# A change to a kernel

A Trainium2 kernel in raw Bass. Each change is traced through the code before it is run; then its result is given, and at the end why.

## The inputs

From the reference program:

~~~python
kernel_name = 'mk_conv_attn_hybrid_d4_conv_nchw512_r4_b388df'
~~~

The reference program's inputs, by name, type and shape:

~~~text
x: float32 [16, 128, 16, 16]
L0_conv_wq_r: float32 [128]
L0_conv_wv_r: float32 [64, 128]
L0_conv_w_up: float32 [128, 64]
L0_conv_wq_l: float32 [64, 128]
L0_conv_wv_l: float32 [64, 128]
L1_conv_W_fc: float32 [384, 128]
L1_conv_b_fc: float32 [384]
L1_conv_W_last: float32 [128, 128]
L1_conv_b_last: float32 [128]
L2_attn_Wq: float32 [128, 128]
L2_attn_Wk: float32 [128, 128]
L2_attn_Wv: float32 [128, 128]
L2_attn_Wo: float32 [128, 128]
L2_ffn_gate_weight: float32 [16, 128]
L2_ffn_w1: float32 [16, 512, 128]
L2_ffn_w2: float32 [16, 128, 512]
L3_attn_Wq: float32 [128, 128]
L3_attn_Wk: float32 [128, 128]
L3_attn_Wv: float32 [128, 128]
L3_attn_Wo: float32 [128, 128]
L3_attn_bo: float32 [128]
L3_ffn_Ws: float32 [128, 8]
L3_ffn_bs: float32 [8]
L3_ffn_W1: float32 [8, 128, 512]
L3_ffn_b1: float32 [8, 512]
L3_ffn_W2: float32 [8, 512, 128]
L3_ffn_b2: float32 [8, 128]
~~~

## The kernel

This version passes the check below. Parts that the changes do not touch are left out, as marked.

~~~python
import concourse.bass as bass
from concourse import mybir
from contextlib import ExitStack, contextmanager
FP32 = mybir.dt.float32
FP32R = mybir.dt.float32r
BF16 = mybir.dt.bfloat16
INT32 = mybir.dt.int32
UINT32 = mybir.dt.uint32
ALU = mybir.AluOpType
ACT = mybir.ActivationFunctionType
AX = mybir.AxisListType
C = 128
IMAGES, N = 16, 256
TOKENS = IMAGES * N
TILES = TOKENS // 128
H, D = 8, 16
# ... lines 17 to 21 left out
E2, K2 = 16, 2
E3, K3 = 8, 1
GN_EPS, LN_EPS, LINEAR_EPS = 1e-5, 1e-5, 0.001
# ... lines 25 to 28 left out
S2, S3 = slot_tiles(E2, K2), slot_tiles(E3, K3)
@contextmanager
def stage(nc, name):
    taken = []
    with ExitStack() as ctx:
        def sb(n, shape, dt=FP32):
            return ctx.enter_context(nc.sbuf_tensor(f"{name}_{n}", shape, dt))
        def sem(n):
            taken.append(ctx.enter_context(nc.semaphore(f"{name}_{n}")))
            return taken[-1]
        yield sb, sem
        with nc.Block() as block:
            @block.gpsimd
            def _(pool):
                for s in taken:
                    pool.sem_clear(s)
def link_on(engine, sem):
    count = [0]
    def link(instruction):
        count[0] += 1
        instruction.then_inc(sem, 1)
        engine.wait_ge(sem, count[0])
    return link
def spatial_gate(nc, x, x_in, w, xf, tokens, consts, ps):
    with stage(nc, "gate") as (sb, sem):
        xn = sb("xn", [128, IMAGES, N])
        stats = sb("stats", [128, IMAGES, 6])
        small = sb("small", [128, 12, IMAGES])
        mean, dev, square, spread, rstd, peak, total, pooled, gate, summed, vw, halves = (
            small[:, i, :] for i in range(12))
        group_mean = sb("group_mean", [128, IMAGES])
        prob = sb("prob", [128, 2, 2, N])
# ... lines 61 to 74 left out
        stats_ready = sem("stats_ready")
        mean_ready = sem("mean_ready")
        grouped = sem("grouped")
        spread_ready = sem("spread_ready")
# ... lines 79 to 83 left out
        prob_ready = sem("prob_ready")
# ... lines 85 to 97 left out
        tokens_ready = sem("tokens_ready")
        chained = sem("chained")
        with nc.Block() as block:
# ... lines 101 to 131 left out
                nc.tensor.transpose(ps[0:C2, 4, 0:IMAGES], q_small[:], consts["ident"][0:IMAGES, 0:IMAGES])\
# ... lines 133 to 210 left out
            def _(dve):
# ... lines 212 to 257 left out
                dve.wait_ge(prob_ready, IMAGES // 2)
                dve.wait_ge(pooled_part, IMAGES // 2)
                link(nc.vector.reciprocal(peak, total))
                nc.vector.tensor_tensor(pooled, pooled, peak, ALU.mult).then_inc(pooled_ready, 1)
# ... lines 262 to 265 left out
                nc.vector.tensor_tensor(summed, summed, gate, ALU.mult).then_inc(small_on_dve, 1)
# ... lines 267 to 271 left out
                nc.vector.tensor_scalar(q_small[:], q_exp[:], q_one[:, 2:3], None, ALU.mult).then_inc(small_on_dve, 1)
# ... lines 273 to 283 left out
                for m in range(IMAGES // 2):
# ... lines 285 to 287 left out
                    for a in range(2):
                        b = 2 * m + a
                        last = nc.vector.scalar_tensor_tensor(out=gated[:, m % 2, a, :], in0=xn[:, b, :],
                                                              scalar=gate[:, b:b + 1], in1=place[:, m % 2, a, :],
                                                              op0=ALU.mult, op1=ALU.mult)
                    last.then_inc(gated_ready, 1)
# ... lines 294 to 321 stand in the diff
        query_ready = sem("query_ready")
        even_ready = sem("even_ready")
        odd_ready = sem("odd_ready")
# ... lines 325 to 331 left out
        maxT_ready = sem("maxT_ready")
        key_scored = sem("key_scored")
        prob_ready = sem("prob_ready")
        causal_kept = sem("causal_kept")
        masked = sem("masked")
# ... lines 337 to 339 left out
        recip_ready = sem("recip_ready")
        normed_ready = sem("normed_ready")
        normed_turned = sem("normed_turned")
# ... lines 343 to 350 stand in the diff
            @block.gpsimd
            def _(pool):
                nc.gpsimd.memset(parts[:].bitcast(FP32), 0.0).then_inc(zeros_set, 1)
# ... lines 354 to 398 stand in the diff
                    t = s - LAG
                    first, second = [], []
                    if s < SLOTS:
                        n, m = s // 4, s % 4
                        if m == 0:
                            pe.wait_ge(query_ready, n + 1)
# ... lines 405 to 411 stand in the diff
                            pe.wait_ge(maxT_ready, t // 4 + 1)
                        if t >= 1:
                            pe.wait_ge(prob_ready, t)
                    def by_query(i, piece):
                        n, m = s // 4, s % 4
                        groups, odd = tiles(m)
# ... lines 418 to 425 stand in the diff
                        rows = slice(32 * groups[i], 32 * groups[i] + 32)
                        b, from_, width, at = block
                        nc.tensor.matmul(ps[:, KEY_SCORE + i, at:at + width], pick[rows, odd, :],
                                         maxT[rows, n % 2, from_:from_ + width], start=True, stop=False)
                    def by_key(i, block):
                        n, m = t // 4, t % 4
                        groups, odd = tiles(m)
                        rows = slice(32 * groups[i], 32 * groups[i] + 32)
                        b, from_, width, at = block
# ... lines 435 to 440 stand in the diff
                                less_maximum(i, blocks[r])
                        for i in range(2):
                            if s < SLOTS:
# ... lines 444 to 450 left out
                def mask_scores(s, columns):
                    if s >= 1:
                        pe.wait_ge(max_ready, s)
                    for i in range(2):
                        for c in range(0, 128, columns):
                            nc.tensor.matmul(ps[c:c + columns, SCORE + i, 0:384], window_mask[:, 0:128][:, c:c + columns],
                                             window_mask[:, 128:512], start=True, stop=False)
# ... lines 458 to 463 left out
                def weigh(n, g):
                    if g == 0:
# ... lines 466 to 484 stand in the diff
                                                     heads[:, g, a, :], ident)
                    mm.then_inc(heads_turned, 1)
                def turn_normed(n):
                    pe.wait_ge(normed_ready, 2 * n + 2)
                    for a in range(2):
                        mm = nc.tensor.transpose(ps[:, TURN, a * 128:(a + 1) * 128], normed[:, a], ident)
# ... lines 491 to 507 stand in the diff
                    if j == 0:
                        if runs(n - 1):
# ... lines 510 to 515 stand in the diff
                        weigh(n - 2, 1)
# ... lines 517 to 529 stand in the diff
                def take_query(n):
# ... lines 531 to 543 stand in the diff
                    act.wait_ge(max_turned, n + 1)
                    if n >= 2:
                        act.wait_ge(key_scored, 8 * (n - 1))
                    nc.scalar.activation(maxT[:, n % 2, :], ps[:, MISC, 0:N], ACT.Copy).then_inc(maxT_ready, 1)
                def exponential(t):
# ... lines 549 to 555 stand in the diff
                    if n >= 1:
                        act.wait_ge(heads_turned, n)
                    nc.scalar.activation(heads[:].rearrange("p g a n -> p (g a n)"), ps[:, HEADS, :],
                                         ACT.Copy).then_inc(heads_ready, 1)
                def take_normed(n):
                    act.wait_ge(normed_turned, n + 1)
                    if n >= 1:
# ... lines 563 to 572 stand in the diff
                        if runs(n - 1):
# ... lines 574 to 590 stand in the diff
                    dve.wait_ge(v_projected, n + 1)
                    if n == 0:
                        dve.wait_ge(zeros_set, 3)
                    if n >= 2:
                        dve.wait_ge(weighted, 2 * n - 2)
# ... lines 596 to 602 stand in the diff
                                out, got, v_bias[:].rearrange("p (r g d) -> p g r d", g=2, d=D), ALU.add)
                    last.then_inc(vaug_ready, 1)
# ... lines 605 to 611 stand in the diff
                                                   axis=AX.X, op=ALU.max, negate=True)
                    last.then_inc(max_ready, 1)
                def split_max(n):
                    dve.wait_ge(max_ready, 4 * n + 4)
                    if n == 0:
                        dve.wait_ge(zeros_set, 1)
# ... lines 618 to 625 left out
                def normalise(n):
# ... lines 627 to 633 left out
                    for a in range(2):
                        nc.vector.tensor_tensor(
                            normed[:, a].rearrange("p (r g d) -> p g r d", g=2, d=D), turned[:, :, a, :, 0:16],
                            recip[:].rearrange("p (g a r) -> p g a r", g=2, a=2)[:, :, a, :, None]
# ... lines 638 to 664 stand in the diff
              "linear": None}[mode]
    blocks = {"softmax": [(0, 0, 256, 0), (1, 0, 256, 256)], "window": [(0, 0, 192, 0), (1, 128, 128, 192)],
              "linear": [(0, 0, 256, 0), (1, 128, 128, 256)]}[mode]
    WIDE = sum(m for _, _, m, _ in blocks)
    ROOM = 384 if mode == "window" else WIDE
    LAG = 6
    with stage(nc, mode) as (sb, sem):
# ... lines 672 to 677 left out
        prob = sb("prob", [128, H, ROOM])
        heads = sb("heads", [128, 2, 2, 128])
        recip = sb("recip", [128, 2, 2, 4])
        normed = sb("normed", [128, 2, 2, 4, 16])
# ... lines 682 to 691 left out
        spread = sem("spread")
# ... lines 693 to 696 left out
        zeros_set = sem("zeros_set")
        bias_added = sem("bias_added")
# ... lines 699 to 703 left out
        maxT_ready = sem("maxT_ready")
        key_scored = sem("key_scored")
        prob_ready = sem("prob_ready")
        causal_kept = sem("causal_kept")
        masked = sem("masked")
# ... lines 709 to 712 left out
        normed_ready = sem("normed_ready")
# ... lines 714 to 716 left out
        tokens_ready = sem("tokens_ready")
        SCORE, KEY_SCORE, HEADS, MISC = 2, 4, 6, 7
        VALUES, OUTPUT = (MISC, MISC) if softmax else (2, 3)
# ... lines 720 to 750 left out
        def runs(n):
            return not isinstance(n, int) or 0 <= n < IMAGES
# ... lines 753 to 769 left out
                def keep_window(n, u, k):
                    pool.wait_ge(prob_ready, 8 * n + k + 1)
                    both = prob[:, k - 1:k + 1, :].rearrange("p h (b n) -> p h b n", b=2)
                    causal, window = both[:, :, :, 0:128], both[:, :, :, 64:192]
                    nc.gpsimd.affine_select(out=causal, in_=causal, pattern=[[0, 2], [0, 2], [1, 128]], base=0,
                                            channel_multiplier=-1, compare_op=ALU.is_ge, fill=0.0)\
                        .then_inc(causal_kept, 1)
                    pool.wait_ge(causal_kept, 4 * n + k // 2 + 1)
                    nc.gpsimd.affine_select(out=window, in_=window, pattern=[[0, 2], [0, 2], [-1, 128]], base=-1,
                                            channel_multiplier=1, compare_op=ALU.is_ge, fill=0.0)\
                        .then_inc(masked, 1)
# ... lines 781 to 806 left out
                        mm = nc.tensor.matmul(ps[:, u, i * N:(i + 1) * N], w["qk"][:, i, :],
                                              src[:, bass.ds(n * N, N)],
                                              start=True, stop=True)
# ... lines 810 to 1007 left out
                def take_heads(n):
                    act.wait_ge(weighted, 2 * n + 2)
                    if after(n, 1):
                        act.wait_ge(heads_turned, n)
                    nc.scalar.activation(heads[:].rearrange("p g a n -> p (g a n)"), ps[:, HEADS, :],
                                         ACT.Copy).then_inc(heads_ready, 1)
                def take_normed(n):
                    act.wait_ge(normed_turned, n + 1)
                    if after(n, 1):
                        act.wait_ge(out_projected, n)
                    nc.scalar.activation(normedT[:].rearrange("p a n -> p (a n)"), ps[:, MISC, 0:N],
                                         ACT.Copy).then_inc(normedT_ready, 1)
# ... lines 1020 to 1073 left out
                def take_values(n, u):
                    dve.wait_ge(v_projected, n + 1)
                    if not after(n, 1):
                        dve.wait_ge(zeros_set, 3 if softmax else 2)
                    if after(n, 2):
                        dve.wait_ge(weighted, 2 * n - 2)
                    for a in range(2):
                        out = vaug[:, u, a, :, 0:16]
                        got = ps[:, VALUES, a * 128:(a + 1) * 128].rearrange("p (h d) -> p h d", d=D)
                        if v_bias is None:
                            last = nc.vector.tensor_copy(out, got)
                        else:
                            last = nc.vector.tensor_tensor(out, got, v_bias[:].rearrange("p (h d) -> p h d", d=D),
                                                           ALU.add)
                    last.then_inc(vaug_ready, 1)
# ... lines 1089 to 1140 left out
                def add_out(n):
                    dve.wait_ge(out_projected, n + 1)
                    if o_bias is not None and not after(n, 1):
                        dve.wait_ge(bias_added, TILES // 8)
                    at = tokens[:, bass.ds(2 * n, 2), :]
                    nc.vector.tensor_tensor(at, at, ps[:, OUTPUT, 0:N].rearrange("p (a c) -> p a c", a=2),
                                            ALU.add).then_inc(tokens_ready, 1)
# ... lines 1148 to 1175 left out
def layer_norm(nc, name, tokens, normed, xf, ident, ps, gate=None):
    CHUNK = 8 if gate is None else 4
    CHUNKS = TILES // CHUNK
    with stage(nc, name) as (sb, sem):
        stats = sb("stats", [128, TILES, 6])
        small = sb("small", [128, 8, TILES])
        mean, dev, square, rest, var, std, rstd, shift = (small[:, i, :] for i in range(8))
# ... lines 1183 to 1185 left out
            sem(n) for n in ("stats_ready", "mean_ready", "var_ready", "std_ready", "scale_ready", "act_normed",
                             "dve_normed", "turned", "taken", "logits_ready"))
# ... lines 1188 to 1190 left out
        with nc.Block() as block:
# ... lines 1192 to 1232 left out
            def _(act):
# ... lines 1234 to 1243 left out
                for c in range(CHUNKS + 1):
                    if c < CHUNKS:
# ... lines 1246 to 1248 left out
                        for t in range(c * CHUNK + 1, (c + 1) * CHUNK, 2):
                            last = nc.scalar.activation(normed[:, t, :], tokens[:, t, :], ACT.Identity,
                                                        bias=shift[:, t:t + 1], scale=rstd[:, t:t + 1])
                        last.then_inc(act_normed, 1)
# ... lines 1253 to 1255 left out
            def _(pe):
                def logits(c):
                    pe.wait_ge(taken, c + 1)
                    experts = gate.shape[1]
# ... lines 1260 to 1264 left out
                for c in range(CHUNKS):
                    pe.wait_ge(act_normed, c + 1)
                    pe.wait_ge(dve_normed, c + 1)
                    if c >= 2:
                        pe.wait_ge(taken, c - 1)
# ... lines 1270 to 1277 left out
def turn_experts(nc, raw, turned, arrived, ident, ps):
    def parts(stage_sem):
        transposed, taken = stage_sem("w1_turned"), stage_sem("w1_taken")
        def tensor(pe):
            pe.wait_ge(arrived, 32)
            for e in range(E2):
                if e >= 4:
                    pe.wait_ge(taken, e - 3)
# ... lines 1286 to 1288 left out
        def scalar(act):
            for e in range(E2):
                act.wait_ge(transposed, e + 1)
# ... lines 1292 to 1302 stand in the diff
        running = [sb(f"running{i}", wide) for i in range(2)]
        top = sb("top", [128, taken, TILES])
        first = sb("first", [128, TILES])
# ... lines 1306 to 1311 left out
        width = slots.shape[1]
# ... lines 1313 to 1325 left out
        with nc.Block() as block:
# ... lines 1327 to 1330 left out
                nc.tensor.matmul(ps[:, 0, 0:TILES * experts], consts["before"][:], flat, start=True,
                                 stop=True).then_inc(counted, 1)
# ... lines 1333 to 1347 left out
            def _(sp):
                sp.wait_ge(zero_set, 2 if width > C else 1)
# ... lines 1350 to 1352 left out
                sp.wait_ge(cleared, tiles // 4 * 16)
            @block.gpsimd
            def _(pool):
# ... lines 1356 to 1358 left out
                pool.wait_ge(cleared, tiles // 4 * 16)
                for k in range(taken):
                    pool.wait_ge(placed, k + 1)
                    for t in range(TILES):
                        nc.gpsimd.indirect_dma_start(
                            out=slots[:, :], out_offset=bass.IndirectOffsetOnAxis(ap=position[:, k, t:t + 1], axis=0),
                            in_=normed[:, t, :], in_offset=None, bounds_check=tiles * 128 - 1).then_inc(scattered, 16)
                pool.wait_ge(scattered, 16 * taken * TILES)
            @block.vector
# ... lines 1368 to 1376 stand in the diff
                for k in range(taken):
                    link(nc.vector.tensor_reduce(out=top[:, k, :], in_=work[:], axis=AX.X, op=ALU.max))
                    link(nc.vector.tensor_tensor(scratch[:], work[:], over(top[:, k, :, None]), ALU.is_equal))
# ... lines 1380 to 1393 left out
                if taken == 2:
                    nc.vector.tensor_tensor(select[:], chosen[0][:], chosen[1][:], ALU.add).then_inc(chosen_ready, 1)
                    nc.vector.tensor_tensor(first[:], top[:, 1, :], top[:, 0, :], ALU.subtract).then_inc(gap_ready, 1)
# ... lines 1397 to 1469 left out
        at = s * 128 if isinstance(s, int) else sp.snap(s * 128)
# ... lines 1471 to 1500 left out
        mm = nc.tensor.matmul(ps[:, bank + r % 2, c * 128:(c + 1) * 128], own[:, r % ring, c * 128:(c + 1) * 128],
                              xT[:, r % 4, :], start=True, stop=True)
    mm.then_inc(up_done, 1)
def expert_sums(nc, slots, tile_expert, w1T, partial, consts, ps):
    with stage(nc, "sums") as (sb, sem):
# ... lines 1506 to 1512 left out
        TURN, UP = 0, 2
# ... lines 1514 to 1562 left out
def mix_means(nc, partial, tile_choice, w2, inverse, weight, tokens, consts, ps):
    PARTS = TILES * E2 // 128
    PER = 128 // E2
# ... lines 1566 to 1569 left out
        spread = sb("spread", [128, PER, C])
# ... lines 1571 to 1575 left out
        turned, weightT_ready, means_ready, means_turned, spread_ready, mixed, added, chained = (
            sem(n) for n in ("turned", "weightT_ready", "means_ready", "means_turned", "spread_ready", "mixed",
                             "added", "chained"))
# ... lines 1579 to 1587 left out
                    mm = nc.tensor.transpose(ps[0:S2, 1, c * 128:(c + 1) * 128], partial[:, :, c], consts["ident"][:])
# ... lines 1589 to 1647 left out
def expert_outputs(nc, slots, outputs, tile_expert, experts, b1_rows, consts, ps):
    with stage(nc, "expert") as (sb, sem):
# ... lines 1650 to 1654 left out
        before = sb("before", [128, 2, F])
# ... lines 1656 to 1664 left out
        TURN, UP, DOWN, BIAS = 0, 2, 4, 6
# ... lines 1666 to 1695 left out
                nc.tensor.transpose(ps[:, BIAS, 0:E3 * FC], b1_rows[:], consts["ident"][0:E3 * FC, 0:E3 * FC])\
# ... lines 1697 to 1757 left out
def add_outputs(nc, outputs, weight, tokens, gathered, out_dram, consts, ps):
    with stage(nc, "last") as (sb, sem):
        result = sb("result", [128, 8, 512])
        arrived = [sem(f"arrived{g}") for g in range(8)]
        scaled, added, turned, taken, stored = (sem(n) for n in ("scaled", "added", "turned", "taken", "stored"))
        with nc.Block() as block:
# ... lines 1764 to 1784 left out
            def _(act):
                for g in range(8):
                    act.wait_ge(turned, g + 1)
                    nc.scalar.activation(result[:, g, :], ps[:, g % 2, :], ACT.Copy).then_inc(taken, 1)
            @block.sync
            def _(sp):
# ... lines 1791 to 1794 left out
                for g in range(8):
                    sp.wait_ge(taken, g + 1)
# ... lines 1797 to 1801 left out
def build(nc, a, out):
    with ExitStack() as ctx:
        def sb(name, shape, dt=FP32, into=ctx):
            return into.enter_context(nc.sbuf_tensor(name, shape, dt))
        def sem(name):
            return ctx.enter_context(nc.semaphore(name))
        ps = ctx.enter_context(nc.psum_tensor("ps", [128, 8, 512], FP32))
        tokens = sb("tokens", [128, TILES, C])
        xf = sb("xf", [128, TOKENS])
        rows = sb("rows", [128, TILES, C + 1])
        normed = rows[:, :, 0:C]
        const_all = sb("const_all", [128, sum(width for width in CONSTS.values())])
        consts, at = {}, 0
        for k, width in CONSTS.items():
            consts[k] = const_all[:, at:at + width]
            at += width
        window = sb("window", [128, 512], BF16)
        spread_rows = sb("spread_rows", [128, 4, 4, 128], FP32R)
        pick = sb("pick", [128, 2, 128], FP32R)
        key_scale = sb("key_scale", [128, 2, 4])
# ... lines 1822 to 1827 left out
        wo = [sb(f"wo{i}", [128, C]) for i in range(3)]
        q_bias = sb("q_bias", [128, 2])
# ... lines 1830 to 1835 stand in the diff
        tile_expert = sb("tile_expert", [128, S2], INT32)
        tile_choice = sb("tile_choice", [128, E2])
        partial = sb("partial", [128, S2, FC])
        weight2 = sb("weight2", [128, TILES, E2])
        weight3 = sb("weight3", [128, TILES])
        inverse = sb("inverse", [128, E2])
        slots = nc.dram_tensor("slots", (S2 * 128, C), FP32, kind="Internal").ap()
        slots3 = nc.dram_tensor("slots3", (S3 * 128, C + 1), FP32, kind="Internal").ap()
# ... lines 1844 to 1854 left out
        with ExitStack() as prep:
# ... lines 1856 to 1868 left out
            with nc.Block() as block:
# ... lines 1870 to 1900 left out
                def _(pe):
# ... lines 1902 to 1904 left out
                        nc.tensor.transpose(ps[:, 0, t * 128:(t + 1) * 128], raw_fc[:, t, :], consts["ident"][:])
                    for i in range(4):
                        nc.tensor.transpose(ps[:, 1, i * 128:(i + 1) * 128], raw[:, i, :], consts["ident"][:])
                    nc.tensor.transpose(ps[:, 2, 0:128], raw[:, 4, :], consts["ident"][:])
                    nc.tensor.transpose(ps[:, 3, 0:E2], raw_gate[:], consts["ident"][0:E2, 0:E2]).then_inc(turned, 1)
# ... lines 1910 to 1918 left out
                def _(dve):
# ... lines 1920 to 1932 left out
                    bias = fc_bias[:].rearrange("p (h t d) -> p t h d", h=H, t=3)
# ... lines 1934 to 1948 left out
                    nc.vector.tensor_copy(v_bias[:], ps[:, 5, 0:128])
        ident = consts["ident"]
        masks = {"rows": window, "keep": consts["causal"]}
# ... lines 1952 to 1965 stand in the diff
        experts2.close()
        experts3 = sb("experts3", [128, E3, F + FC * C + FC + C])
        b1_rows = sb("b1_rows", [E3 * FC, 128])
        with nc.Block() as block:
            @block.sync
            def _(sp):
# ... lines 1972 to 1978 left out
                sp.dma_start(experts3[:, :, F + FC * C + FC:],
                             a["L3_ffn_b2"].rearrange("(o e) n -> o e n", o=1).to_broadcast([128, E3, C]))\
                    .then_inc(last_in, 16)
        layer_norm(nc, "norm2", tokens, normed, xf, ident, ps)
# ... lines 1983 to 1989 stand in the diff
            def _(sp):
                sp.wait_ge(last_in, 16 * (FC + 3))
        expert_outputs(nc, slots3, outputs, tile_expert, experts3, b1_rows, consts, ps)
        add_outputs(nc, outputs, weight3, tokens, normed, out, consts, ps)
def constants():
# ... lines 1995 to 1999 left out
    def blocks(first, second):
# ... lines 2001 to 2007 left out
    spread = np.stack([same & (time % 2 == 0), same & (time % 2 == 1),
# ... lines 2009 to 2033 left out
    given = {k: np.ascontiguousarray(v) for k, v in inputs.items()}
# ... lines 2035 to 2044 left out
~~~

## The check

Each version is built for the chip and then run in the instruction-level simulator with its race detector on. The run must end, and the outputs must be finite and agree with the reference within bounds. A version can fail by a data race, a semaphore race, a deadlock, NaN or inf, wrong values, a read of memory that it has not written, or a refusal by the build. The simulator fills memory that was never written with NaN and refuses most reads of bytes that still belong to an earlier tile.

## Change 1, to the kernel above

~~~diff
--- before.py
+++ after.py
@@ -294,28 +294,33 @@
                     for b in (2 * m + 4, 2 * m + 5):
                         if b < IMAGES:
                             widen(b)
-def attend(nc, mode, src, tokens, w, consts, q_bias, key_scale, v_bias, o_bias, pick, window_mask, ps):
+def attend(nc, xf, tokens, rows, weights, consts, q_bias, key_scales, v_bias, o_bias, pick, window_mask, gate, logits,
+           ps):
     ident = consts["ident"]
-    windowed = mode == "window"
-    pieces = [(0, 0, 128, 64), (1, 64, 192, 192)] if windowed else [(0, 0, 256, 0), (1, 0, 256, 256)]
-    blocks = [(0, 0, 192, 0), (1, 128, 128, 192)] if windowed else [(0, 0, 256, 0), (1, 0, 256, 256)]
-    WIDE = sum(m for _, _, m, _ in blocks)
-    ROOM = 384 if windowed else WIDE
+    PIECES = [[(0, 0, 256, 0), (1, 0, 256, 256)], [(0, 0, 128, 64), (1, 64, 192, 192)]]
+    BLOCKS = [[(0, 0, 256, 0), (1, 0, 256, 256)], [(0, 0, 192, 0), (1, 128, 128, 192)]]
+    WIDE = [512, 320]
     LAG = 5
-    SLOTS = 4 * IMAGES
+    COUNT = 2 * IMAGES
+    SLOTS = 4 * COUNT
     SCORE, KEY_SCORE, PROJECT, HEADS, TURN, MISC = 0, 2, 4, 5, 6, 7
-    with stage(nc, mode) as (sb, sem):
+    with stage(nc, "attend") as (sb, sem):
         query = sb("query", [128, 3, N])
         key = sb("key", [128, 3, 2, N])
         negmax = sb("negmax", [128, 2, 2, 4, 2])
         parts = sb("parts", [128, 2, 128], FP32R)
         maxT = sb("maxT", [128, 2, N], FP32R)
         vaug = sb("vaug", [128, 2, 2, 2, 4, 32])
-        prob = sb("prob", [128, 4, 2, ROOM])
+        prob = sb("prob", [128, 4, 2 * 512])
         heads = sb("heads", [128, 2, 2, 128])
         recip = sb("recip", [128, 16])
         normed = sb("normed", [128, 2, 128])
         normedT = sb("normedT", [128, 2, 128])
+        stats = sb("stats", [128, 2, 2, 6])
+        spread = sb("spread", [128, 2, 2, 2])
+        rstd = sb("rstd", [128, 2, 2])
+        rowsT = sb("rowsT", [128, 2, N])
+        power = sb("power", [128, 2])
         zeros_set = sem("zeros_set")
         bias_added = sem("bias_added")
         qk_projected = sem("qk_projected")
@@ -343,8 +348,24 @@
         normedT_ready = sem("normedT_ready")
         out_projected = sem("out_projected")
         tokens_ready = sem("tokens_ready")
+        stats_ready = sem("stats_ready")
+        spread_ready = sem("spread_ready")
+        eps_added = sem("eps_added")
+        rstd_ready = sem("rstd_ready")
+        rows_ready = sem("rows_ready")
+        rows_turned = sem("rows_turned")
+        rowsT_ready = sem("rowsT_ready")
+        logits_done = sem("logits_done")
+        logits_taken = sem("logits_taken")
         def runs(n):
-            return 0 <= n < IMAGES
+            return 0 <= n < COUNT
+        def windowed(n):
+            return n >= IMAGES
+        def image(n):
+            return n % IMAGES
+        def of_pair(m, in_window):
+            room = 384 if in_window else 512
+            return prob[:, m, 0:2 * room].rearrange("p (h n) -> p h n", h=2)
         def tiles(m):
             return (2 * (m % 2), 2 * (m % 2) + 1), m // 2
         with nc.Block() as block:
@@ -354,45 +375,62 @@
                 nc.gpsimd.memset(vaug[:], 0.0).then_inc(zeros_set, 1)
                 pool.wait_ge(zeros_set, 2)
                 nc.gpsimd.memset(vaug[:, :, :, :, :, 16:17], 1.0).then_inc(zeros_set, 1)
-                if windowed:
-                    nc.gpsimd.memset(prob[:, :, :, WIDE:], 0.0).then_inc(zeros_set, 1)
-                    pool.wait_ge(zeros_set, 4)
-                if o_bias is not None:
-                    for t in range(0, TILES, 8):
-                        nc.gpsimd.tensor_tensor(tokens[:, t:t + 8, :], tokens[:, t:t + 8, :],
-                                                o_bias[:, None, :].to_broadcast([128, 8, C]), ALU.add)\
-                            .then_inc(bias_added, 1)
-                if windowed:
-                    for t in range(SLOTS):
-                        pool.wait_ge(prob_ready, t + 1)
-                        both = prob[:, t % 4].rearrange("p h (b n) -> p h b n", b=2)
-                        causal, recent = both[:, :, :, 0:128], both[:, :, :, 64:192]
-                        nc.gpsimd.affine_select(out=causal, in_=causal, pattern=[[0, 2], [0, 2], [1, 128]], base=0,
-                                                channel_multiplier=-1, compare_op=ALU.is_ge, fill=0.0)\
-                            .then_inc(causal_kept, 1)
-                        pool.wait_ge(causal_kept, t + 1)
-                        nc.gpsimd.affine_select(out=recent, in_=recent, pattern=[[0, 2], [0, 2], [-1, 128]], base=-1,
-                                                channel_multiplier=1, compare_op=ALU.is_ge, fill=0.0)\
-                            .then_inc(masked, 1)
+                nc.gpsimd.memset(power[:], -0.5).then_inc(zeros_set, 1)
+                pool.wait_ge(zeros_set, 4)
+                for t in range(0, TILES, 8):
+                    nc.gpsimd.tensor_tensor(tokens[:, t:t + 8, :], tokens[:, t:t + 8, :],
+                                            o_bias[:, None, :].to_broadcast([128, 8, C]), ALU.add)\
+                        .then_inc(bias_added, 1)
+                def keep_window(t):
+                    k = t - 4 * IMAGES
+                    pool.wait_ge(prob_ready, t + 1)
+                    both = prob[:, t % 4, 0:768].rearrange("p (h b n) -> p h b n", h=2, b=2)
+                    causal, recent = both[:, :, :, 0:128], both[:, :, :, 64:192]
+                    nc.gpsimd.affine_select(out=causal, in_=causal, pattern=[[0, 2], [0, 2], [1, 128]], base=0,
+                                            channel_multiplier=-1, compare_op=ALU.is_ge, fill=0.0)\
+                        .then_inc(causal_kept, 1)
+                    pool.wait_ge(causal_kept, k + 1)
+                    nc.gpsimd.affine_select(out=recent, in_=recent, pattern=[[0, 2], [0, 2], [-1, 128]], base=-1,
+                                            channel_multiplier=1, compare_op=ALU.is_ge, fill=0.0)\
+                        .then_inc(masked, 1)
+                def normalise_rows(n):
+                    pool.wait_ge(spread_ready, n + 1)
+                    nc.gpsimd.tensor_scalar(rstd[:, n % 2], spread[:, n % 2, :, 1], LN_EPS, None, ALU.add)\
+                        .then_inc(eps_added, 1)
+                    pool.wait_ge(eps_added, n + 1)
+                    nc.gpsimd.tensor_tensor(rstd[:, n % 2], rstd[:, n % 2], power[:], ALU.pow).then_inc(rstd_ready, 1)
+                    pool.wait_ge(rstd_ready, n + 1)
+                    for a in range(2):
+                        t = 2 * image(n) + a
+                        last = nc.gpsimd.tensor_scalar(rows[:, t, 0:C], tokens[:, t, :], spread[:, n % 2, a, 0:1],
+                                                       rstd[:, n % 2, a:a + 1], ALU.subtract, ALU.mult)
+                    last.then_inc(rows_ready, 1)
+                for s in range(4 * (COUNT + 6)):
+                    if 4 * IMAGES <= s - LAG < SLOTS:
+                        keep_window(s - LAG)
+                    if s % 4 == 1 and runs(s // 4 - 4):
+                        normalise_rows(s // 4 - 4)
             @block.tensor
             def _(pe):
                 def project(n):
                     if n >= 1:
                         pe.wait_ge(query_ready, n)
-                        pe.wait_ge(even_ready, n)
                         pe.wait_ge(odd_ready, n)
+                    if windowed(n):
+                        pe.wait_ge(rowsT_ready, n - IMAGES + 1)
                     if n >= 5:
                         pe.wait_ge(tokens_ready, n - 4)
                     for i in range(2):
-                        mm = nc.tensor.matmul(ps[:, PROJECT, i * N:(i + 1) * N], w["qk"][:, i, :],
-                                              src[:, n * N:(n + 1) * N], start=True, stop=True)
+                        mm = nc.tensor.matmul(ps[:, PROJECT, i * N:(i + 1) * N], weights[windowed(n)]["qk"][:, i, :],
+                                              xf[:, image(n) * N:(image(n) + 1) * N], start=True, stop=True)
                     mm.then_inc(qk_projected, 1)
                 def project_v(n):
                     if n >= 1:
                         pe.wait_ge(maxT_ready, n)
                     for a in range(2):
                         mm = nc.tensor.matmul(ps[:, MISC, a * 128:(a + 1) * 128],
-                                              src[:, n * N + a * 128:n * N + (a + 1) * 128], w["v"][:],
+                                              xf[:, image(n) * N + a * 128:image(n) * N + (a + 1) * 128],
+                                              weights[windowed(n)]["v"][:],
                                               start=True, stop=True)
                     mm.then_inc(v_projected, 1)
                 def score_pairs(s):
@@ -405,7 +443,7 @@
                             pe.wait_ge(even_ready, n + 1)
                         if m == 2:
                             pe.wait_ge(odd_ready, n + 1)
-                        if s >= 1 and not windowed:
+                        if s >= 1 and not windowed(n):
                             pe.wait_ge(max_ready, s)
                     if t >= 0:
                         if t % 4 == 0:
@@ -418,8 +456,8 @@
                         rows = slice(32 * groups[i], 32 * groups[i] + 32)
                         a, from_, width, at = piece
                         return nc.tensor.matmul(ps[:, SCORE + i, at:at + width], query[rows, n % 3, a * 128:(a + 1) * 128],
-                                                key[rows, n % 3, odd, from_:from_ + width], start=not windowed,
-                                                stop=not windowed or a == 1)
+                                                key[rows, n % 3, odd, from_:from_ + width], start=not windowed(n),
+                                                stop=not windowed(n) or a == 1)
                     def less_maximum(i, block):
                         n, m = t // 4, t % 4
                         groups, odd = tiles(m)
@@ -435,6 +473,7 @@
                         return nc.tensor.matmul(ps[:, KEY_SCORE + i, at:at + width],
                                                 key[rows, n % 3, odd, b * 128:(b + 1) * 128],
                                                 query[rows, n % 3, from_:from_ + width], start=False, stop=True)
+                    pieces, blocks = PIECES[windowed(s // 4)], BLOCKS[windowed(t // 4)]
                     for r in range(2):
                         if t >= 0:
                             for i in range(2):
@@ -466,19 +505,23 @@
                         pe.wait_ge(vaug_ready, n + 1)
                         if n >= 1:
                             pe.wait_ge(heads_ready, n)
-                    pe.wait_ge(masked if windowed else prob_ready, 4 * n + 2 * g + 2)
-                    products = [(0, 0, 192, 0), (1, 128, 128, 192)] if windowed else [(0, 0, 256, 0), (1, 0, 256, 256)]
-                    for b, from_, width, at in products:
+                    if windowed(n):
+                        pe.wait_ge(masked, 4 * (n - IMAGES) + 2 * g + 2)
+                    else:
+                        pe.wait_ge(prob_ready, 4 * n + 2 * g + 2)
+                    for b, from_, width, at in BLOCKS[windowed(n)]:
                         for r in range(4):
                             c = g * N + from_
                             mm = nc.tensor.matmul(ps[32 * r:32 * r + 32, HEADS, c:c + width], vaug[:, n % 2, b, g, r, :],
-                                                  prob[:, 2 * g + r // 2, r % 2, at:at + width], start=b == 0,
-                                                  stop=b == 1, skip_group_check=windowed)
+                                                  of_pair(2 * g + r // 2, windowed(n))[:, r % 2, at:at + width], start=b == 0,
+                                                  stop=b == 1, skip_group_check=windowed(n))
                     mm.then_inc(weighted, 1)
                 def turn_heads(n):
                     pe.wait_ge(heads_ready, n + 1)
                     if n >= 1:
                         pe.wait_ge(normedT_ready, n)
+                    if n >= 3:
+                        pe.wait_ge(rowsT_ready, n - 2)
                     for g in range(2):
                         for a in range(2):
                             mm = nc.tensor.transpose(ps[:, TURN, (2 * g + a) * 128:(2 * g + a + 1) * 128],
@@ -491,17 +534,33 @@
                     mm.then_inc(normed_turned, 1)
                 def project_out(n):
                     pe.wait_ge(normedT_ready, n + 1)
-                    pe.wait_ge(odd_ready, min(n + 5, IMAGES))
+                    pe.wait_ge(odd_ready, min(n + 5, COUNT))
                     if n >= 1:
                         pe.wait_ge(tokens_ready, n)
                     for a in range(2):
                         mm = nc.tensor.matmul(ps[:, PROJECT, a * 128:(a + 1) * 128], normedT[:, a, :],
-                                              w["o"][:], start=True, stop=True)
+                                              weights[windowed(n)]["o"][:], start=True, stop=True)
                     mm.then_inc(out_projected, 1)
+                def turn_rows(n):
+                    pe.wait_ge(rows_ready, n + 1)
+                    pe.wait_ge(normed_ready, min(2 * n + 6, 2 * COUNT))
+                    for a in range(2):
+                        mm = nc.tensor.transpose(ps[:, TURN, N + a * 128:N + (a + 1) * 128],
+                                                 rows[:, 2 * image(n) + a, 0:C], ident)
+                    mm.then_inc(rows_turned, 1)
+                def gate_logits(n):
+                    k = n - IMAGES
+                    pe.wait_ge(rowsT_ready, n + 1)
+                    pe.wait_ge(maxT_ready, min(n + 5, COUNT))
+                    if k >= 1:
+                        pe.wait_ge(logits_taken, k)
+                    for a in range(2):
+                        mm = nc.tensor.matmul(ps[:, MISC, N + a * E2:N + (a + 1) * E2],
+                                              rowsT[:, k % 2, a * 128:(a + 1) * 128], gate[:, :], start=True,
+                                              stop=True)
+                    mm.then_inc(logits_done, 1)
                 project(0)
-                if windowed:
-                    mask_scores(0, 128)
-                for s in range(4 * (IMAGES + 3)):
+                for s in range(4 * (COUNT + 6)):
                     n, j = s // 4, s % 4
                     if s < SLOTS + LAG:
                         score_pairs(s)
@@ -510,6 +569,8 @@
                             turn_max(n - 1)
                         if runs(n + 1):
                             project(n + 1)
+                        if runs(n - 5):
+                            turn_rows(n - 5)
                         if runs(n - 3):
                             turn_normed(n - 3)
                     if j == 1 and runs(n - 2):
@@ -517,13 +578,15 @@
                     if j == 2:
                         if runs(n):
                             project_v(n)
+                        if runs(n - 5) and windowed(n - 5):
+                            gate_logits(n - 5)
                         if runs(n - 3):
                             project_out(n - 3)
                         if runs(n - 2):
                             turn_heads(n - 2)
                     if j == 3 and runs(n - 1):
                         weigh(n - 1, 0)
-                    if windowed and s + 1 < SLOTS:
+                    if s + 1 < SLOTS and windowed((s + 1) // 4):
                         mask_scores(s + 1, 32 if j % 2 else 128)
             @block.scalar
             def _(act):
@@ -531,13 +594,14 @@
                     act.wait_ge(qk_projected, n + 1)
                     if n >= 3:
                         act.wait_ge(key_scored, 8 * n - 16)
-                    if q_bias is not None:
+                    if not windowed(n):
                         took = nc.scalar.activation(query[:, n % 3, :], ps[:, PROJECT, 0:N], ACT.Identity,
                                                     bias=q_bias[:, 0:1])
                     else:
                         took = nc.scalar.activation(query[:, n % 3, :], ps[:, PROJECT, 0:N], ACT.Copy)
                     took.then_inc(query_ready, 1)
                 def take_even(n):
+                    key_scale = key_scales[:, windowed(n)]
                     nc.scalar.activation(key[:, n % 3, 0, :], ps[:, PROJECT, N:2 * N], ACT.Identity,
                                          scale=key_scale[:, 0:1], bias=key_scale[:, 2:3]).then_inc(even_ready, 1)
                 def take_max(n):
@@ -549,7 +613,8 @@
                     act.wait_ge(key_scored, 2 * t + 2)
                     if t >= 4:
                         act.wait_ge(weighted, 2 * (t // 4 - 1) + t % 4 // 2 + 1)
-                    nc.scalar.activation(prob[:, t % 4, :, 0:WIDE], ps[:, KEY_SCORE:KEY_SCORE + 2, 0:WIDE],
+                    wide = WIDE[windowed(t // 4)]
+                    nc.scalar.activation(of_pair(t % 4, windowed(t // 4))[:, :, 0:wide], ps[:, KEY_SCORE:KEY_SCORE + 2, 0:wide],
                                          ACT.Exp).then_inc(prob_ready, 1)
                 def take_heads(n):
                     act.wait_ge(weighted, 2 * n + 2)
@@ -563,10 +628,26 @@
                         act.wait_ge(out_projected, n)
                     nc.scalar.activation(normedT[:].rearrange("p a n -> p (a n)"), ps[:, TURN, 0:N],
                                          ACT.Copy).then_inc(normedT_ready, 1)
+                def take_rows(n):
+                    act.wait_ge(rows_turned, n + 1)
+                    if not windowed(n):
+                        out = xf[:, n * N:(n + 1) * N]
+                    else:
+                        if n >= IMAGES + 2:
+                            act.wait_ge(logits_done, n - IMAGES - 1)
+                        out = rowsT[:, n % 2, :]
+                    nc.scalar.activation(out, ps[:, TURN, N:2 * N], ACT.Copy).then_inc(rowsT_ready, 1)
                 take_query(0)
                 take_even(0)
-                for s in range(4 * (IMAGES + 3)):
+                for s in range(4 * (COUNT + 6)):
                     n, j = s // 4, s % 4
+                    if j == 1:
+                        if runs(n - 3):
+                            take_normed(n - 3)
+                        if runs(n - 5):
+                            take_rows(n - 5)
+                    if j == 2 and runs(n - 2):
+                        take_heads(n - 2)
                     if 0 <= s - LAG < SLOTS:
                         exponential(s - LAG)
                     if j == 0:
@@ -574,17 +655,12 @@
                             take_max(n - 1)
                         if runs(n + 1):
                             take_query(n + 1)
-                    if j == 1:
-                        if runs(n + 1):
                             take_even(n + 1)
-                        if runs(n - 3):
-                            take_normed(n - 3)
-                    if j == 2 and runs(n - 2):
-                        take_heads(n - 2)
             @block.vector
             def _(dve):
                 def take_odd(n):
                     dve.wait_ge(even_ready, n + 1)
+                    key_scale = key_scales[:, windowed(n)]
                     nc.vector.tensor_scalar(key[:, n % 3, 1, :], ps[:, PROJECT, N:2 * N], key_scale[:, 1:2],
                                             key_scale[:, 3:4], ALU.mult, ALU.add).then_inc(odd_ready, 1)
                 def take_values(n):
@@ -596,7 +672,7 @@
                     for a in range(2):
                         out = vaug[:, n % 2, a, :, :, 0:16]
                         got = ps[:, MISC, a * 128:(a + 1) * 128].rearrange("p (r g d) -> p g r d", g=2, d=D)
-                        if v_bias is None:
+                        if windowed(n):
                             last = nc.vector.tensor_copy(out, got)
                         else:
                             last = nc.vector.tensor_tensor(
@@ -605,7 +681,7 @@
                 def maximum(s):
                     (r, _), odd = tiles(s % 4)
                     dve.wait_ge(scored, 2 * s + 2)
-                    width = 192 if windowed else 256
+                    width = 192 if windowed(s // 4) else 256
                     last = nc.vector.tensor_reduce(out=negmax[:, s // 4 % 2, :, r:r + 2, odd].rearrange("p a r -> p r a"),
                                                    in_=ps[:, SCORE:SCORE + 2, 0:2 * width].rearrange(
                                                        "p r (a n) -> p r a n", a=2),
@@ -638,27 +714,49 @@
                             .to_broadcast([128, 2, 4, 16]), ALU.mult).then_inc(normed_ready, 1)
                 def add_out(n):
                     dve.wait_ge(out_projected, n + 1)
-                    if o_bias is not None and n == 0:
+                    if n == 0:
                         dve.wait_ge(bias_added, TILES // 8)
-                    at = tokens[:, 2 * n:2 * n + 2, :]
+                    at = tokens[:, 2 * image(n):2 * image(n) + 2, :]
                     nc.vector.tensor_tensor(at, at, ps[:, PROJECT, 0:N].rearrange("p (a c) -> p a c", a=2),
                                             ALU.add).then_inc(tokens_ready, 1)
+                def measure_rows(n):
+                    dve.wait_ge(tokens_ready, n + 1)
+                    for a in range(2):
+                        last = nc.vector.bn_stats(stats[:, n % 2, a, :], tokens[:, 2 * image(n) + a, :])
+                    last.then_inc(stats_ready, 1)
+                    dve.wait_ge(stats_ready, n + 1)
+                    if n >= 2:
+                        dve.wait_ge(rows_ready, n - 1)
+                    for a in range(2):
+                        last = nc.vector.bn_aggr(spread[:, n % 2, a, :], stats[:, n % 2, a, :])
+                    last.then_inc(spread_ready, 1)
+                def take_logits(n):
+                    k = n - IMAGES
+                    dve.wait_ge(logits_done, k + 1)
+                    nc.vector.tensor_copy(logits[:, 2 * k:2 * k + 2, :],
+                                          ps[:, MISC, N:N + 2 * E2].rearrange("p (a e) -> p a e", a=2))\
+                        .then_inc(logits_taken, 1)
                 take_odd(0)
-                for s in range(4 * (IMAGES + 3)):
+                for s in range(4 * (COUNT + 6)):
                     n, j = s // 4, s % 4
                     if s < SLOTS:
                         maximum(s)
                         if j == 3:
                             split_max(n)
+                    if j == 0 and runs(n - 4):
+                        measure_rows(n - 4)
                     if j == 1 and runs(n + 1):
                         take_odd(n + 1)
-                    if j == 2 and runs(n):
-                        take_values(n)
+                    if j == 2:
+                        if runs(n - 5) and windowed(n - 5):
+                            take_logits(n - 5)
+                        if runs(n):
+                            take_values(n)
+                        if runs(n - 3):
+                            add_out(n - 3)
                     if j == 3:
                         if runs(n - 2):
                             normalise(n - 2)
-                        if runs(n - 3):
-                            add_out(n - 3)
 def attention(nc, mode, src, tokens, w, ident, q_bias, v_bias, o_bias, spread_rows, pick, mask, ps):
     softmax = mode != "linear"
     pieces = {"softmax": [(0, 0, 256, 0), (1, 0, 256, 256)], "window": [(0, 0, 128, 0), (1, 64, 192, 128)],
@@ -1292,11 +1390,11 @@
                 nc.scalar.activation(turned[:, e, :], ps[:, 2 + e % 4, :], ACT.Copy).then_inc(taken, 1)
         return tensor, scalar
     return parts
-def route(nc, name, experts, taken, tiles, bias, consts, normed, slots, position, tile_expert, weight, counts,
+def route(nc, name, experts, taken, tiles, given, bias, consts, normed, slots, position, tile_expert, weight, counts,
           tile_choice, ps, beside=None):
     with stage(nc, name) as (sb, sem):
         wide = [128, TILES, experts]
-        logits = sb("logits", wide)
+        logits = sb("logits", wide) if given is None else given
         chosen = [sb(f"chosen{k}", wide) for k in range(taken)]
         scratch = sb("scratch", wide)
         select = sb("select", wide) if taken > 1 else chosen[0]
@@ -1368,9 +1466,7 @@
             def _(dve):
                 link = link_on(dve, chained)
                 got = ps[:, 7, 0:TILES * experts].rearrange("p (t e) -> p t e", e=experts)
-                if bias is None:
-                    link(nc.vector.tensor_copy(logits[:], got))
-                else:
+                if given is None:
                     link(nc.vector.tensor_tensor(logits[:], got, over(bias[:, None, :]), ALU.add))
                 index = over(consts["index"][:, None, 0:experts])
                 work = logits
@@ -1830,6 +1926,7 @@
         v_bias = sb("v_bias", [128, 128])
         o_bias = sb("o_bias", [128, 2, C])
         gate2 = sb("gate2", [C, E2])
+        logits2 = sb("logits2", [128, TILES, E2])
         gate3 = sb("gate3", [C, E3])
         gate3_bias = sb("gate3_bias", [128, E3])
         position = sb("position", [128, K2, TILES], UINT32)
@@ -1952,14 +2049,11 @@
         weights = [{"qk": wqk[i], "v": wv[i], "o": wo[i]} for i in range(3)]
         spatial_gate(nc, x, x_in, w, xf, tokens, consts, ps)
         first_input.close()
-        attend(nc, "softmax", xf, tokens, weights[0], consts, q_bias, key_scale[:, 0], v_bias, o_bias[:, 0, :], pick,
-               None, ps)
-        layer_norm(nc, "norm0", tokens, normed, xf, ident, ps)
-        attend(nc, "window", xf, tokens, weights[1], consts, None, key_scale[:, 1], None, None, pick, window, ps)
-        layer_norm(nc, "norm1", tokens, normed, None, ident, ps, gate2)
+        attend(nc, xf, tokens, rows, weights, consts, q_bias, key_scale, v_bias, o_bias[:, 0, :], pick, window, gate2,
+               logits2, ps)
         with ExitStack() as turning:
             w1T = sb("w1T", [128, E2, F], into=turning)
-            route(nc, "route2", E2, K2, S2, None, consts, normed, slots, position, tile_expert, weight2, inverse,
+            route(nc, "route2", E2, K2, S2, logits2, None, consts, normed, slots, position, tile_expert, weight2, inverse,
                   tile_choice, ps, beside=turn_experts(nc, w1_raw, w1T, experts_in, ident, ps))
             expert_sums(nc, slots, tile_expert, w1T, partial, consts, ps)
             mix_means(nc, partial, tile_choice, w2, inverse, weight2, tokens, consts, ps)
@@ -1983,7 +2077,7 @@
         attention(nc, "linear", xf, tokens, weights[2], ident, None, None, o_bias[:, 1, :], spread_rows, pick,
                   masks, ps)
         layer_norm(nc, "norm3", tokens, normed, None, ident, ps, gate3)
-        route(nc, "route3", E3, K3, S3, gate3_bias, consts, rows, slots3, position, tile_expert[:, 0:S3], weight3, None,
+        route(nc, "route3", E3, K3, S3, None, gate3_bias, consts, rows, slots3, position, tile_expert[:, 0:S3], weight3, None,
               None, ps)
         with nc.Block() as block:
             @block.sync
~~~

### Trace

1. Hunks in order.
- `attend` header: one pass over COUNT=32 images (SLOTS=128), with PIECES/BLOCKS/WIDE per mode. `prob` becomes [128,4,1024], and stats, spread, rstd, rowsT and power are new.
- Nine semaphores, plus `windowed`, `image`, `of_pair`.
- Pool: the pad memset goes, a power memset arrives, `keep_window` and `normalise_rows` are new.
- PE: `project` drops its even_ready wait and waits rowsT_ready. `turn_rows` uses TURN[256:512], `gate_logits` uses MISC[256:288].
- ACT: `take_rows`, and reordered calls. DVE: `measure_rows`, `take_logits`, `add_out` moved to j==2.
- `route` takes `given`; `logits2` is added; norm0 and norm1 go.

2. Removed pad memset. Window `both` spans 0:768 as (h=2, b=2, n=192), and `recent` reads 64:192 and 256:384 of each head, while exp writes only 0:320. Who writes 320:384 and 704:768? Slots 60..63 wrote all 1024 columns of each m in softmax mode through `of_pair(..., False)`. Those bytes are finite, and `weigh` reads only up to 192+128=320 per head. No unwritten read.

3. Prob reuse at the mode change. exponential(64) waits weighted 2*15+0+1=31, which is weigh(15,0), the reader of m=0 and 1. exponential(66) waits 32. `keep_window(64)` waits prob_ready 65, k=0 and causal_kept 1. weigh(16,0) waits masked 2 and weigh(31,1) waits masked 4*15+4=64. The counts agree.

4. Zero counts: parts, vaug, ones, power give 4, and Pool waits 4 before the bias adds. Consumers wait 1 or 3. Could power be counted in place of ones? Both are Pool memsets of one queue, a strict FIFO by the Trainium skill's PSUM page, and power is issued last. `power` is covered by the wait for 4.

5. PROJECT bank. Dropping even_ready is covered: `take_odd` has `dve.wait_ge(even_ready, n + 1)`, so odd_ready n implies it. project(n) at step 4(n-1) follows project_out(n-5), and tokens_ready n-4 is that add_out. project_out(n) at 4n+14 follows project(n+4), and odd_ready min(n+5,32) matches.

6. xf overwritten in place. take_rows(0) writes xf[:,0:256] after rows_turned 1. turn_rows(0) is issued at step 20, after project(0) and project_v(0), and matmuls complete in order. project(16) at step 60 waits rowsT_ready 1; project(31) waits 16; take_rows(15) sits at step 81 against 120. project_v comes later on the same PE queue.

7. TURN bank. turn_rows(k) at step 4(k+5) waits normed_ready 2k+6, normalise(k+2); the last turn_heads is k+2 at 4k+18. Do ACT's reads finish first? turn_heads(n) waits normedT_ready n and rowsT_ready n-2, and take_rows(n-3) is the latest. At the tail, turn_rows(31) at step 144 has no such turn_heads. The previous reader take_rows(30) is covered by gate_logits(30) at 142, which waits rowsT_ready 31. take_normed(31) at 137 precedes take_rows(29), covered by gate_logits(29). In a shared step ACT first waits normed_turned, after both PE writes. Ordered, tail included.

8. MISC bank. PE issues project_v(n), then gate_logits(n-5); DVE issues take_logits, then take_values. So DVE starts reading after logits_done, when both writes are over. gate_logits(21) at n=26 waits maxT_ready 26, take_max(25), and the tail is capped at 32. start=True clears bits, not v's data, and both groups are closed. The next turn_max's waits are left out, but it turns what split_max(n) writes, which DVE does after both reads.

9. rowsT and logits. take_rows(18) waits logits_done 1, gate_logits(16), the earlier reader of parity 0. logits[:,2k:2k+2] fills 0..31 for k=0..15. `route` then starts with `work = logits`, written a stage earlier on the same names. The index order 2k+a is the tile order.

10. Norm chain. add_out(n) → tokens_ready n+1 → bn_stats → stats_ready wait → bn_aggr, whose columns are mean and variance. For n>=2 bn_aggr waits rows_ready n-1, normalise_rows(n-2), which frees spread[n%2] and, through spread_ready, rstd[n%2]. Pool waits eps_added and rstd_ready between dependent ops. Pow of (var+eps) by -0.5 gives the right scale. All operands are SBUF, so Pool touches no PSUM. Whether `ALU.pow` in a Pool tensor_tensor is accepted, the Trainium skill does not say; a small risk remains.

11. tokens and rows reused by image 16. add_out(16) writes tokens[0:2] after out_projected 17, which PE issues long after turn_rows(0), which waited rows_ready 1 from Pool's read. rows[0:2] is rewritten only after spread_ready 17, itself behind that chain.

12. Is there a cycle? Step 4n:
- PE turn_rows(n-5) needs Pool at 4n-3, DVE measure at 4n-4 and add_out at 4n-6.
- ACT at 4n does take_query and take_even(n+1) after PE project(n+1), and DVE take_odd follows at 4n+1.
- ACT at 4n+1 takes normed and rows, both turned by PE at 4n.

At 4n+2 take_heads(n-2) needs weigh(n-2,1) of 4n+1, whose last probability t=4n-5 was made at ACT step 4n and masked by Pool at 4n. PE project_out(n-3) needs normedT from ACT 4n+1 and odd_ready n+2 from DVE 4n+1. DVE add_out then follows. mask_scores(s+1) needs only maximum(s), first in DVE's step. No edge points forward.

13. Mode change in scores. PE at step 63 calls mask_scores(64,32), which waits max_ready 64 before writing SCORE. score_pairs(64) then skips its own wait and uses start=False. score_pairs(63) waits 63. `pieces` follows s//4 and `blocks` follows t//4, so slots 64..68 mix window queries with softmax keys correctly. The parameters are chosen per n: q_bias and v_bias only below 16, o_bias added once.

14. Indices and space. `weights[windowed(n)]` is ordinary Python; `key_scales[:, windowed(n)]` indexes with a bool, an int subclass, likely accepted. Growth is about 4.5 KiB in attend and 2 KiB later; the total cannot be formed because declarations are left out.

15. No race, stall or wrong index follows from the printed lines. The riskiest new access is turn_rows into TURN beside ACT and DVE readers, closed by `pe.wait_ge(normed_ready, min(2 * n + 6, 2 * COUNT))`, the rowsT_ready wait in turn_heads and, at the tail, that in gate_logits. Residual doubt lies in pow legality, bool indexing and space. The forecast is a pass.

Verdict before the run: it passes the check (chance of passing: 80 in 100).

### Result

The version passed the check. It also gave the right result on a Trainium2 chip.

## Why change 1 passed

A near version deadlocked:

~~~text
DeadlockException: Deadlock detected!
simulate(): machine quiescent with 26 timeline(s) still parked — deadlock:
  core 0 I-1518: parked on SemWait { wait: SyncWait { sync_type: semaphore, id: 171, ant_name: Some("attend_rowsT_ready"), wait_mode: sem_ge_imm, wait_value: Some(1), wait_reg: None }, receive_overhead_ns: 29 }
  core 0 I-5144: parked on SemWait { wait: SyncWait { sync_type: semaphore, id: 152, ant_name: Some("attend_key_scored"), wait_mode: sem_ge_imm, wait_value: Some(30), wait_reg: None }, receive_overhead_ns: 4 }
[cut]
~~~

From that version to this one:

~~~diff
--- before.py
+++ after.py
@@ -521,6 +521,6 @@
                     if n >= 1:
                         pe.wait_ge(normedT_ready, n)
-                    if n >= 2:
-                        pe.wait_ge(rowsT_ready, n - 1)
+                    if n >= 3:
+                        pe.wait_ge(rowsT_ready, n - 2)
                     for g in range(2):
                         for a in range(2):
@@ -544,4 +544,5 @@
                 def turn_rows(n):
                     pe.wait_ge(rows_ready, n + 1)
+                    pe.wait_ge(normed_ready, min(2 * n + 6, 2 * COUNT))
                     for a in range(2):
                         mm = nc.tensor.transpose(ps[:, TURN, N + a * 128:N + (a + 1) * 128],
@@ -569,8 +570,8 @@
                         if runs(n + 1):
                             project(n + 1)
+                        if runs(n - 5):
+                            turn_rows(n - 5)
                         if runs(n - 3):
                             turn_normed(n - 3)
-                        if runs(n - 5):
-                            turn_rows(n - 5)
                     if j == 1 and runs(n - 2):
                         weigh(n - 2, 1)
~~~

The easiest place to break is the double use of the TURN bank. `turn_heads(n)` must not write it while ACT still reads image rows there, and its wait must not name rows that PE turns later.

In the near version `turn_heads(2)`, at step 18, waited `rowsT_ready` 1. That needs `take_rows(0)`, hence `turn_rows(0)`, which PE issues only at step 20. The message shows both ends: one wait parked on `attend_rowsT_ready` at 1, and one on `attend_key_scored` at 30. The second is `exponential(14)`, whose scores come from `score_pairs(19)`, behind the stuck step 18. Likely these are PE and ACT, since the message names no engine.

The passing line is `pe.wait_ge(rowsT_ready, n - 2)` from n = 3. It asks for `take_rows(n-3)`, whose transpose PE issued two steps before.

The looser wait leaves other pairs on TURN. `pe.wait_ge(normed_ready, min(2 * n + 6, 2 * COUNT))` keeps `turn_rows` behind DVE's reads. Placing `turn_rows` before `turn_normed` puts both PE writes ahead of `normed_turned`, which ACT awaits first. The rule, that a wait on an in-order queue cannot be met by that queue's later work, follows from the code and the message.

The trace in hindsight. The forecast was right. Step 7 decided the bank ordering, tail included, and its numbers recount correctly.

Step 12 reaches the true "No edge points forward" but omits the edge that broke the near version: `turn_heads(n-2)` at 4n+2 waits `rowsT_ready` n-4, given by `take_rows(n-5)` at ACT step 4n+1. It also omits `normed_ready` 2n-4, from `normalise(n-3)` at DVE step 4n-1.

Step 14, "about 4.5 KiB in attend", is false: the new attend buffers take 2,200 B per partition and `logits2` 2,048 B, so 4,248 B.

The result settles the doubts on `ALU.pow`, bool indexing and space. Step 8's turn_max order rested partly on left-out lines, and step 14 guessed at indexing.

To carry over. When pipelined stages share a PSUM bank, turn each new wait into the issue step of the instruction that meets it, and check that the waiting in-order queue does not issue that instruction's producer later; after loosening such a wait, recheck every reader of the bank.
